# A change to a kernel

A Trainium2 kernel in raw Bass. Each change is traced through the code before it is run; then its result is given, and at the end why.

## The inputs

From the reference program:

~~~python
kernel_name = 'mk_gnn_preln_d2_gnn_r16_3212a0'
~~~

The reference program's inputs, by name, type and shape:

~~~text
x: float32 [6250, 16]
src: int32 [206250]
dst: int32 [206250]
edge_attr_16: float32 [206250, 16]
edge_type_230: int32 [206250]
L0_gnn_rel_weight: float32 [230, 16, 16]
L0_gnn_loop_weight: float32 [16, 16]
L0_gnn_rel_emb: float32 [230, 16]
L1_gnn_W_msg: float32 [16, 256]
L1_gnn_b_msg: float32 [256]
L1_gnn_W_attn: float32 [16, 256]
L1_gnn_b_attn: float32 [256]
~~~

## The kernel

This version passes the check below. Parts that the changes do not touch are left out, as marked.

~~~python
from contextlib import ExitStack
import concourse.bass as bass
from concourse import mybir
F32 = mybir.dt.float32
BF16 = mybir.dt.bfloat16
I32 = mybir.dt.int32
I16 = mybir.dt.int16
U32 = mybir.dt.uint32
ALU = mybir.AluOpType
ACT = mybir.ActivationFunctionType
AX = mybir.AxisListType
ds = bass.ds
N, D, E, R = 6250, 16, 206250, 230
PN = 125
C = N // PN
GP = 128
GC = -(-N // GP)
LASTP = N - (GC - 1) * GP
IO = D * D
BLK = 6
NBW = 8
S = BLK * NBW
MINB = 3
HALF = BLK // 2
NHW, MINH = 2 * NBW, 2 * MINB
NV = 128
# ... lines 27 to 29 left out
NW = 9 * WCH
KE = 6 * D + 4
HI, MID, LO = 0, 3 * D, 5 * D
# ... lines 33 to 35 left out
ROW = 110
NROW = E // ROW
# ... lines 38 to 43 stand in the diff
EPS = 1e-6
MIN_NORM = 1e-10
# ... lines 46 to 52 stand in the diff
            return ctx.enter_context(nc.sbuf_tensor(name, shape, dt))
        def sem(name):
            return ctx.enter_context(nc.semaphore(name))
        arena = sb("arena", [128, 2 * S * IO])
        def at(off, n, p=PN, dt=F32):
            v = arena[0:p, off:off + n]
            return v if dt is F32 else v.bitcast(dt)
# ... lines 60 to 70 left out
        src_sb = at(17300, EPP, dt=I32)
        htan6 = at(18960, C * KT // 2).bitcast(BF16).rearrange("p (c j k) -> p c j k", j=6, k=D + 1)
        winint, winpos = at(o, WCH, GC, I32), at(o + WCH, WCH, GC)
# ... lines 74 to 79 stand in the diff
            return at(o + NROW + (C + 1) * ROW + i * C * D, GC * D, GP).rearrange("p (c d) -> p c d", d=D)
# ... lines 81 to 87 stand in the diff
        tabtmp = stage[0:1, 4608:4608 + NW // 2].bitcast(I16)
        wraw, wres = stage[0:D + 1, 11100:11100 + 2 * IO], stage[0:D + 1, 11612:11612 + 2 * IO]
# ... lines 90 to 97 left out
        sl = work[0:GP, S * D:S * D + 6 * S].rearrange("p (j s) -> p j s", s=S)
        macc = work[0:GP, 0:BLK * IO].rearrange("p (s c) -> p s c", c=IO)
# ... lines 100 to 116 stand in the diff
        h2 = gtmp(4)
        lamsum = sb("lamsum", [GP, GC + 1])
        tabs = sb("tabs", [128, NW], I16)
        ident = sb("ident", [128, 128])
        identb = sb("identb", [128, 128], BF16)
        tri = sb("tri", [PN, PN])
        ones = sb("ones", [GP, GP])
# ... lines 124 to 130 stand in the diff
        iotaf = sb("iotaf", [GP, NV])
        firsts = sb("firsts", [PN, RPP])
        cnt = sb("cnt", [PN, C + 1])
        rowi = sb("rowi", [PN, C + 1], I32)
        start0 = sb("start0", [PN, C + 1])
        key = sb("key", [PN, C])
# ... lines 137 to 142 stand in the diff
        nrm = sb("nrm", [GP, 8, C])
        bstf = sb("bstf", [GP, 2])
        bst = sb("bst", [GP, 2], I32)
        rem = sb("rem", [GP, 2])
        keep = sb("keep", [GP, 2])
        keepbig = sb("keepbig", [GP, 2])
        blkidx = sb("blkidx", [GP, 2, S], I32)
# ... lines 150 to 161 stand in the diff
        psW = ctx.enter_context(nc.psum_tensor("psW", [128, 2, 1024], F32))
        psS = ctx.enter_context(nc.psum_tensor("psS", [128, 512], F32))
# ... lines 164 to 176 stand in the diff
        tgath, hgath = (m["tg0"], m["tg1"]), (m["hg0"], m["hg1"])
        block = ctx.enter_context(nc.Block())
        def bc(v, n):
            return v.unsqueeze(len(v.shape)).to_broadcast(list(v.shape) + [n])
# ... lines 181 to 183 left out
        def window(eng, k):
            v = eng.value_load(tabgn[:, ds(k, 1)], min_val=0, max_val=GC * NHW + NHW - 1)
            return v // NHW, v % NHW + 1
# ... lines 187 to 189 left out
        def _(sp):
            sp.dma_start(rec[:, :, 0:D], x.rearrange("(p c) d -> p c d", p=PN)).then_inc(m["x_in"], 16)
            sp.dma_start(dst_sb, dst.rearrange("(p e) -> p e", p=PN)).then_inc(m["dst_in"], 16)
            sp.wait_ge(m["wzero"], 1)
            sp.dma_start(relW[0:D, 0:RO].rearrange("i (r o) -> i r o", o=D), relw.rearrange("r i o -> i r o")).then_inc(m["relw_in"], 16)
            sp.dma_start(relW[D:D + 1, 0:RO], relemb.rearrange("(a r) o -> a (r o)", a=1)).then_inc(m["relw_in"], 16)
# ... lines 196 to 202 stand in the diff
            sp.wait_ge(m["rsplit"], 1)
            for j, part in enumerate((0, 1, 2, 0, 1, 0)):
                sp.dma_start(relW6[j * (D + 1):(j + 1) * (D + 1), :], rparts[:, part, :]).then_inc(m["relw6_in"], 16)
# ... lines 206 to 213 stand in the diff
                    sp.wait_ge(m["tbl_sb"], t * 8 + (4 * j + 4 + 2))
# ... lines 215 to 230 stand in the diff
            pool.memset(tri[:], 1.0).then_inc(m["init"], 1)
# ... lines 232 to 238 left out
            pool.wait_ge(m["firsts_ready"], 1)
            pool.dma_start(first_d.rearrange("(p c) -> p c", p=PN), firsts[:]).then_inc(m["firsts_dram"], 16)
# ... lines 241 to 243 left out
            for c in range(C + 1):
                pool.indirect_dma_start(out=dstblk[:, c, :], out_offset=None, in_=dst.rearrange("(r w) -> r w", w=ROW),
                                        in_offset=bass.IndirectOffsetOnAxis(ap=rowi[:, c:c + 1].bitcast(U32), axis=0)).then_inc(m["rows_in"], 16)
# ... lines 247 to 249 left out
            for c in range(C):
                pool.indirect_dma_start(out=info_d, out_offset=bass.IndirectOffsetOnAxis(ap=ranki[:, c:c + 1].bitcast(U32), axis=0),
                                        in_=rec[:, c, :], in_offset=None).then_inc(m["info_dram"], 16)
# ... lines 253 to 255 left out
            for a in (0, full // 2):
                pool.dma_start(info[:, a:a + full // 2, :],
                               info_d[a * GP:(a + full // 2) * GP, :].rearrange("(g p) w -> p g w", p=GP)).then_inc(m["info_in"], 16)
            pool.dma_start(info[0:LASTP, full, :], info_d[full * GP:N, :]).then_inc(m["info_in"], 16)
            pool.wait_ge(m["win_ready"], 16)
            pairs = pool.value_load(npair[0:1, 0:1], min_val=(GC + 1) // 2, max_val=NW // 2 - 2)
# ... lines 262 to 268 stand in the diff
            def pair_block(w, q):
                pool.wait_ge(m["bst_ready"], w + 1)
                pool.sem_inc(m["passed"], 1)
                pool.indirect_dma_start(out=blkidx[:, q, :], out_offset=None, in_=pairp_d.rearrange("(e a) -> e a", a=1),
                                        in_offset=bass.IndirectOffsetOnAxis(ap=bst[:, q:q + 1].bitcast(U32), axis=0)).then_inc(m["blk_in"], 16)
            def gather(rows, idx, q, b, n, done):
                for s in range(b * n, (b + 1) * n):
                    pool.indirect_dma_start(out=gath[:, q, s, :], out_offset=None, in_=rows,
                                            in_offset=bass.IndirectOffsetOnAxis(ap=idx[:, q, s:s + 1].bitcast(U32), axis=0)).then_inc(done[q], 16)
            pair_block(0, 0)
            with pool.Fori(0, pairs) as i:
                for q in range(2):
                    k = 2 * i + q
                    _, nh = window(pool, k)
                    pool.wait_ge(m["blk_in"], 16 * k + 16)
                    pool.wait_ge(m["l0_math"], k + 1)
                    pool.sem_inc(m["passed"], 1)
                    for b in range(MINH):
                        gather(table_d, blkidx, q, b, HALF, tgath)
                    if q:
                        pool.wait_ge(tgath[0], pool.snap(cum[0]) * (16 * HALF))
                        pool.sem_inc(m["passed"], 1)
                    else:
                        with pool.If(i > 0):
                            pool.wait_ge(tgath[1], pool.snap(cum[1]) * (16 * HALF))
                            pool.sem_inc(m["passed"], 1)
                    pair_block(k + 1, 1 - q)
                    for b in range(MINH, NHW):
                        with pool.If(nh > b):
                            gather(table_d, blkidx, q, b, HALF, tgath)
                    pool.reg_add(cum[q], cum[q], nh)
# ... lines 300 to 327 stand in the diff
                w = pool.snap(sent)
                pool.wait_ge(m["fin"], w + 1)
                pool.sem_inc(m["passed"], 1)
                with pool.If(w > 0):
                    pool.wait_ge(m["out_done"], w * 16)
                    pool.sem_inc(m["passed"], 1)
# ... lines 334 to 360 stand in the diff
        @block.tensor
        def _(pe):
# ... lines 363 to 389 left out
            nc.tensor.matmul(psS[0:PN, NV:2 * NV], tri[:], ncls, start=True, stop=True).then_inc(m["cls_ps"], 1)
# ... lines 391 to 397 left out
            pairs, nstep = steps(pe)
# ... lines 399 to 406 left out
            cumb, nhp = pe.alloc_register("cumBp"), pe.alloc_register("nhPrev")
# ... lines 408 to 414 stand in the diff
                    for j in range(8):
                        last = nc.tensor.transpose(psTb[0:KE, t % 3, j, 0:GP], efs[:, 8 * t + j, :], identb[0:GP, 0:GP])
                    last.then_inc(m["efT_ps"], 1)
# ... lines 418 to 423 left out
            def exp_sums(q, h):
                for s in range(h * HALF, (h + 1) * HALF):
                    nc.tensor.matmul(psS[0:GP, 0:IO], ident[0:GP, 0:GP], score[:, q, s, :], start=False, stop=False)
            def prod_sums(h):
# ... lines 428 to 434 stand in the diff
                for q in range(2):
                    k = 2 * i + q
                    _, nh = window(pe, k)
                    nb = blocks(nh)
                    tb, prev = pe.snap(cumb), pe.snap(nhp)
                    pe.wait_ge(m["efT_sb"], k * (S // 8) + (S // 8 + 3))
                    for h in range(NHW):
# ... lines 442 to 445 left out
                                weights(0, q, h, tb * 4)
# ... lines 447 to 457 stand in the diff
                            if h < MINH:
# ... lines 459 to 471 left out
            prev = pe.snap(nhp)
# ... lines 473 to 479 stand in the diff
            nc.scalar.activation(nrm[0:PN, 1, :], nrm[0:PN, 0, :], ACT.Sqrt).then_inc(m["std_ready"], 1)
# ... lines 481 to 483 left out
            nc.scalar.copy(rparts[:, 0, :], relW).then_inc(m["rhi_done"], 1)
            act.wait_ge(m["rres_done"], 1)
            nc.scalar.copy(rparts[:, 1, :], relW).then_inc(m["rmid_done"], 1)
# ... lines 487 to 494 left out
                        act.sem_inc(m["passed"], 1)
# ... lines 496 to 510 left out
            pairs = act.value_load(npair[0:1, 0:1], min_val=(GC + 1) // 2, max_val=NW // 2 - 2)
            with act.Fori(0, pairs) as i:
                for q in range(2):
# ... lines 514 to 517 left out
                    nc.scalar.activation(sl[:, 3, :], sl[:, 2, :], ACT.Tanh, scale=SQC).then_inc(m["th_ready"], 1)
# ... lines 519 to 522 left out
            act.wait_ge(m["hnorm"], 3)
# ... lines 524 to 552 stand in the diff
                        nc.scalar.activation(v, v, ACT.Exp).then_inc(m["exp_done"], 1)
                    with act.If(nh % 2 > 0):
                        act.wait_ge(m["sub_done"], tb + nb)
                        v = score[:, q, ds((nh - 1) // 2 * BLK, HALF), :]
                        nc.scalar.activation(v, v, ACT.Exp).then_inc(m["exp_done"], 1)
                    act.reg_add(cumb, cumb, nb)
        @block.vector
# ... lines 560 to 566 stand in the diff
            V.memset(urow[:, 0:IO], -BIG)
# ... lines 568 to 582 left out
            def tt(o, a, b, op):
                V.tensor_tensor(o, a, b, op)
                V.drain()
            def ts(o, a, s1, s2, op0, op1=None):
                if op1 is None:
                    V.tensor_scalar(o, a, s1, None, op0)
                else:
                    V.tensor_scalar(o, a, s1, s2, op0, op1)
                V.drain()
# ... lines 592 to 604 left out
            V.tensor_copy(firsts[:], dst_sb.rearrange("p (r w) -> p r w", w=ROW)[:, :, 0]).then_inc(m["firsts_ready"], 1)
# ... lines 606 to 630 left out
            V.tensor_tensor(relW, relW, rparts[:, 0, :], ALU.subtract)
# ... lines 632 to 637 stand in the diff
            V.tensor_copy(nodeid[:], nodei[:])
            V.tensor_copy(iotaf[:], iotai[:])
            V.drain()
            dve.wait_ge(m["firstrow_in"], 16)
# ... lines 642 to 645 left out
            ts(cnt[:], cnt[:], -1.0, 0.0, ALU.add, ALU.max)
# ... lines 647 to 652 stand in the diff
            V.drain()
# ... lines 654 to 725 left out
            V.tensor_copy(nidx[:, 0:GC - 1], info[:, 0:GC - 1, 2 * D + 2])
# ... lines 727 to 732 stand in the diff
            ts(col[:, 5:6], col[:, 5:6], -float(GC), None, ALU.add)
# ... lines 734 to 737 left out
            pairs, nstep = steps(dve)
# ... lines 739 to 759 left out
            deg = info[:, :, 2 * D + 1]
            def window_start(w, q, done):
                g, _ = window(dve, w)
                n = tabs[0:GP, ds(w, 1)]
                V.scalar_tensor_tensor(bstf[:, q:q + 1], n, float(S), start[:, ds(g, 1)], ALU.mult, ALU.add)
                V.scalar_tensor_tensor(rem[:, q:q + 1], n, -float(S), deg[:, ds(g, 1)], ALU.mult, ALU.add)
                V.tensor_scalar(keep[:, q:q + 1], n, 1.0, None, ALU.min)
                V.drain()
                V.tensor_scalar(keepbig[:, q:q + 1], keep[:, q:q + 1], -1.0, 2.0 * BIG, ALU.add, ALU.mult)
                V.tensor_scalar(bst[:, q:q + 1], bstf[:, q:q + 1], float(E), None, ALU.min)
                V.drain().then_inc(done, 1)
# ... lines 771 to 776 stand in the diff
                    k = 2 * i + q
                    G = gath[:, q, :, :]
                    g, nh = window(dve, k)
                    dve.reg_add(cum[q], cum[q], nh)
                    V.tensor_scalar(valid[:, q, :], iotaf[:, 0:S], rem[:, q:q + 1], None, ALU.is_lt)
                    if q:
                        dve.wait_ge(m["blk_in"], 16 * k)
                        dve.sem_inc(m["passed"], 1)
# ... lines 785 to 787 left out
                            dve.sem_inc(m["passed"], 1)
# ... lines 789 to 810 left out
                    V.tensor_tensor(numer[:, ds(g, 1), :].rearrange("p a d -> p (a d)"),
# ... lines 812 to 821 stand in the diff
            V.tensor_scalar(nrm[:, 0, 0:GC], deg[:, 0:GC], 1.0, None, ALU.max).then_inc(m["hnorm"], 1)
# ... lines 823 to 863 left out
            norm_relu(h2, xnew[:, 0:GC, :], gtmp(3), nrm[:, :, 0:GC], m["hnorm"], m["hnorm_out"], 3)
# ... lines 865 to 923 stand in the diff
                        hb = gath[:, q, ds(b * BLK + HALF * s, HALF), :]
                        V.tensor_tensor(dst_ap.rearrange("p s (i o) -> p s i o", o=D),
                                        psW[0:GP, s, 0:HALF * IO].rearrange("p (s i o) -> p s i o", i=D, o=D),
                                        bc(hb, D), ALU.mult).then_inc(m["w_free"], free)
# ... lines 928 to 930 left out
                        V.drain()
# ... lines 932 to 938 stand in the diff
                    with dve.If(odd > 0):
# ... lines 940 to 962 stand in the diff
                        for s in range(halves):
# ... lines 964 to 968 left out
                        V.tensor_tensor(pr, pr, blk.rearrange("p s c -> p (s c)"), ALU.mult).then_inc(m["q_ready"], 1)
# ... lines 970 to 972 left out
                        messages(last, 1)
# ... lines 974 to 981 stand in the diff
    import numpy as _np
# ... lines 983 to 991 left out
    scratch = [nc.dram_tensor(n, s, t, kind="Internal").ap() for n, s, t in (
# ... lines 993 to 997 left out
~~~

## The check

Each version is built for the chip and then run in the instruction-level simulator with its race detector on. The run must end, and the outputs must be finite and agree with the reference within bounds. A version can fail by a data race, a semaphore race, a deadlock, NaN or inf, wrong values, a read of memory that it has not written, or a refusal by the build. The simulator fills memory that was never written with NaN and refuses most reads of bytes that still belong to an earlier tile.

## Change 1, to the kernel above

~~~diff
--- before.py
+++ after.py
@@ -38,6 +38,9 @@
 RPP = NROW // PN
 EPP = E // PN
 INFO = 2 * D + 4
+ERP = E // PN
+ECH = 50
+CHR = ERP // ECH
 BIG = 2.0 ** 120
 CURV = 0.01
 SQC = 0.1
@@ -46,7 +49,8 @@
 BALL = 1e-5
 LN_EPS = 1e-5
 def build(nc, x, src, dst, efeat, etype, relw, loopw, relemb, wmsg, bmsg, wattn, battn, out, scratch):
-    table_d, srcp_d, pairp_d, efp_d, h2_d, first_d, info_d = scratch
+    table_d, srcp_d, pairp_d, _, h2_d, first_d, info_d = scratch
+    ef6_d = nc.dram_tensor("ef6", ((E + S) * KE,), BF16, kind="Internal").ap()
     ctx = ExitStack()
     with ctx:
         def sb(name, shape, dt=F32):
@@ -74,6 +78,9 @@
         winhot, winrel = at(o + 2 * WCH, WCH, GC), at(o + 3 * WCH, WCH, GC)
         lhs = at(21200, 3 * GP, GC).rearrange("p (j n) -> p j n", j=3)
         rec = at(22700, C * INFO).rearrange("p (c w) -> p c w", w=INFO)
+        efc = at(0, 2 * CHR * D).rearrange("p (q r d) -> p q r d", q=2, d=D)
+        efres = at(2 * CHR * D, CHR * D).rearrange("p (r d) -> p r d", d=D)
+        ef6 = at(3 * CHR * D, CHR * KE).bitcast(BF16).rearrange("p (q r k) -> p q r k", q=2, k=KE)
         def tmp(i):
             return at(o + NROW + (C + 1) * ROW + i * C * D, C * D).rearrange("p (c d) -> p c d", d=D)
         def gtmp(i):
@@ -81,7 +88,8 @@
         stage = sb("stage", [128, RING * BLK * IO + S * KE // 2 + S * GP])
         prod = stage[0:GP, 0:RING * BLK * IO]
         o2 = RING * BLK * IO
-        efs = stage[0:GP, o2:o2 + S * KE // 2].bitcast(BF16).rearrange("p (s k) -> p s k", k=KE)
+        efrow = stage[0:GP, o2:o2 + S * KE // 2].bitcast(BF16)
+        efs = efrow.rearrange("p (s k) -> p s k", k=KE)
         o2 += S * KE // 2
         efT = stage[0:KE, o2:o2 + S * GP].bitcast(BF16).rearrange("k (q s n) -> k q s n", q=2, n=GP)
         tabgn = stage[127:128, o2:o2 + NW // 2].bitcast(I16)
@@ -100,17 +108,14 @@
         def col256(j, n=1):
             return work[0:GP, BLK * IO + j * IO:BLK * IO + (j + n) * IO]
         mold, ratio = col256(0), col256(1)
-        mred = ratio
-        total = col256(2, 2).rearrange("p (a c) -> p a c", a=2)
-        mnew = col256(4, 2).rearrange("p (q c) -> p q c", q=2)
-        diff = col256(6, 2).rearrange("p (q c) -> p q c", q=2)
+        total = col256(2, 2)
+        mnew, diff = col256(4), col256(5)
         cfac = col256(8, 2).rearrange("p (q c) -> p q c", q=2)
         gath = sb("gath", [GP, 2, S, D])
         efraw = sb("efraw", [GP, 2, max(S * D, EPP // 2)])
         et_sb = efraw[0:PN, :, :].rearrange("p q n -> p (q n)")[:, 0:EPP].bitcast(I32)
         pair_sb = et_sb
-        efin = efraw[:, 0, 0:S * D].rearrange("p (s d) -> p s d", d=D)
-        efres = efraw[:, 1, 0:S * D].rearrange("p (s d) -> p s d", d=D)
+        carry = efraw[:, 0, 0:2 * IO]
         wst = sb("wst", [KE, 2 * IO], BF16)
         info = sb("info", [GP, GC + 1, INFO])
         xnew = sb("xnew", [GP, GC + 1, D])
@@ -124,7 +129,7 @@
         zero = sb("zero", [1, 512], BF16)
         urow = sb("urow", [1, 2 * IO], BF16)
         pad1 = sb("pad1", [1, D])
-        padrow = gath[0:1, 0, :, :].rearrange("p s d -> p (s d)")
+        padrow = gath[0:1, :, :, :].rearrange("p q s d -> p (q s d)")
         nodei = sb("nodei", [PN, C + 1], I32)
         nodeid = sb("nodeid", [PN, C + 1])
         iotai = sb("iotai", [GP, NV], I32)
@@ -137,6 +142,7 @@
         rank = sb("rank", [PN, C])
         ranki = sb("ranki", [PN, C], I32)
         nidx = sb("nidx", [GP, GC + 1], I32)
+        nidx1 = sb("nidx1", [GP, GC + 1], I32)
         col = sb("col", [GC, 8])
         npairf = sb("npairf", [GP, 1])
         npair = sb("npair", [GP, 1], I32)
@@ -150,12 +156,16 @@
         hidx = sb("hidx", [GP, 2, S], I32)
         valid = sb("valid", [GP, 2, S])
         wv = work[0:GP, 0:2 * WCH].rearrange("p (a n) -> p a n", a=2)
-        valid2 = sb("valid2", [GP, S])
+        winst = sb("winst", [GP, 2, 2])
+        winno = sb("winno", [GP, 2])
+        evalid = sb("evalid", [GP, S], I32)
+        ebst = sb("ebst", [GP, 2], I32)
+        erem = sb("erem", [GP, 2])
+        ekeep = sb("ekeep", [GP, 2])
+        ekeepbig = sb("ekeepbig", [GP, 2])
         npad = sb("npad", [GP, 1])
         lsum = sb("lsum", [GP, 1])
         nsum = sb("nsum", [GP, D])
-        gx = sb("gx", [GP, 2, D + 1])
-        gid = sb("gid", [GP, 2], I32)
         orow = sb("orow", [GP, 2, D])
         oidx = sb("oidx", [GP, 2], I32)
         ft = sb("ft", [GP, D])
@@ -164,13 +174,13 @@
         psT = ctx.enter_context(nc.psum_tensor("psT", [128, 12, 128], F32))
         psTb = psT[:, :, :].rearrange("p a n -> p (a n)").bitcast(BF16).rearrange("p (t s n) -> p t s n", t=3, n=128)
         names = ("x_in dst_in edges_in relw_in wts_in wzero pads_ready const var_ready std_ready htan_ready hT_ps hT_sb "
-                 "tbl_ps tbl_sb tbl_out0 tbl_out1 firsts_ready firsts_dram firstrow_in rows_ready rows_in "
-                 "cls_ready cls_ps pair_ready pair_out srcp_out efp_out pad_out "
+                 "srcp_ready tbl_ps tbl_sb tbl_out0 tbl_out1 firsts_ready firsts_dram firstrow_in rows_ready rows_in "
+                 "cls_ready cls_ps pair_ready pair_out srcp_out pad_out efc_in0 efc_in1 ef6_split ef6_out0 ef6_out1 "
                  "loop_ready rhi_done rres_done rmid_done rsplit relw6_in rec_ready info_dram info_in deg_T plan_col plan_ps "
                  "win_ready win_hot win_ps "
                  "passed tab_ready wraw_in wsplit win_iota loop_n loop_t "
                  "bst_ready blk_in tg0 tg1 l0_math n2_ready th_ready hnorm hnorm_out h2_ready h2_out "
-                 "bst1_ready src_in ef_in idx_ready hi_done res_done mid_done lo_done valid_in "
+                 "keep_ready src_in ef_in valid_in mold_ready tot_done carry_done "
                  "hg0 hg1 h_free efT_ps efT_sb w_ready w_free d_ready c_ready "
                  "sub_done exp_done q_ready q_free sum_done sum_read fin out_done init").split()
         m = {n: sem("s_" + n) for n in names}
@@ -196,7 +206,6 @@
             sp.dma_start(relW[0:D, RO:RO + D], loopw).then_inc(m["relw_in"], 16)
             sp.dma_start(src_sb, src.rearrange("(p e) -> p e", p=PN)).then_inc(m["edges_in"], 16)
             sp.dma_start(et_sb, etype.rearrange("(p e) -> p e", p=PN)).then_inc(m["edges_in"], 16)
-            sp.dma_start(srcp_d[0:E].rearrange("(a b) -> a b", b=250), src.rearrange("(a b) -> a b", b=250)).then_inc(m["srcp_out"], 16)
             for j, (wt, bias) in enumerate(((wattn, battn), (wmsg, bmsg))):
                 sp.dma_start(wraw[0:D, j * IO:(j + 1) * IO], wt).then_inc(m["wraw_in"], 16)
                 sp.dma_start(wraw[D:D + 1, j * IO:(j + 1) * IO], bias.rearrange("(a c) -> a c", a=1)).then_inc(m["wraw_in"], 16)
@@ -206,8 +215,12 @@
             sp.wait_ge(m["pads_ready"], 1)
             sp.dma_start(srcp_d[E:E + S].rearrange("(a b) -> a b", a=1), padrow[:, 0:S].bitcast(I32)).then_inc(m["pad_out"], 16)
             sp.dma_start(pairp_d[E:E + S].rearrange("(a b) -> a b", a=1), padrow[:, 0:S].bitcast(I32)).then_inc(m["pad_out"], 16)
-            sp.dma_start(efp_d[E * D:(E + S) * D].rearrange("(a b) -> a b", a=1), padrow).then_inc(m["pad_out"], 16)
-            sp.dma_start(h2_d[N:N + 1, :], pad1[:]).then_inc(m["pad_out"], 16)
+            for a in range(2):
+                sp.dma_start(ef6_d[E * KE + a * (S * KE // 2):E * KE + (a + 1) * (S * KE // 2)].rearrange("(a b) -> a b", a=1),
+                             padrow[:, 0:S * KE // 4].bitcast(BF16)).then_inc(m["pad_out"], 16)
+            sp.dma_start(h2_d[0:1, :], pad1[:]).then_inc(m["pad_out"], 16)
+            sp.wait_ge(m["srcp_ready"], 1)
+            sp.dma_start(srcp_d[0:E].rearrange("(p e) -> p e", p=PN), src_sb).then_inc(m["srcp_out"], 16)
             rows = table_d.rearrange("(p c r) d -> p c (r d)", p=PN, c=C)
             with sp.Fori(0, C // 2) as t:
                 for j in range(2):
@@ -215,16 +228,34 @@
                     for a, b in ((0, 112), (112, PN)):
                         sp.dma_start(rows[a:b, ds(2 * t + j, 1), :].rearrange("p a n -> p (a n)"),
                                      tbl[a:b, j, :]).then_inc(m[f"tbl_out{j}"], 16)
-            sp.dma_start(efp_d[0:E * D].rearrange("(a b) -> a b", b=1375),
-                         efeat.rearrange("e d -> (e d)").rearrange("(a b) -> a b", b=1375)).then_inc(m["efp_out"], 16)
             sp.wait_ge(m["wsplit"], 1)
             for j, part in enumerate((0, 1, 2, 0, 1, 0)):
                 sp.dma_start(wst[j * D:(j + 1) * D, :], wparts[0:D, part, :]).then_inc(m["wts_in"], 16)
             for part in range(3):
                 sp.dma_start(wst[6 * D + part:6 * D + part + 1, :], wparts[D:D + 1, part, :]).then_inc(m["wts_in"], 16)
             sp.dma_start(wst[KE - 1:KE, :], urow[:]).then_inc(m["wts_in"], 16)
-            sp.wait_ge(m["efp_out"], 16)
             sp.wait_ge(m["wts_in"], 16 * 10)
+            sp.wait_ge(m["tbl_out0"], 2 * 16 * (C // 2))
+            sp.wait_ge(m["tbl_out1"], 2 * 16 * (C // 2))
+            efrows = efeat.rearrange("(p c r) d -> p c (r d)", p=PN, c=ECH)
+            ef6rows = ef6_d[0:E * KE].rearrange("(p c n) -> p c n", p=PN, c=ECH)
+            def chunk_in(c, j):
+                sp.dma_start(efc[:, j, :, :].rearrange("p r d -> p (r d)"), efrows[:, c, :]).then_inc(m[f"efc_in{j}"], 16)
+            for j in range(2):
+                chunk_in(j, j)
+            def chunk_out(rows, j):
+                sp.dma_start(rows, ef6[:, j, :, :].rearrange("p r k -> p (r k)")).then_inc(m[f"ef6_out{j}"], 16)
+            with sp.Fori(0, ECH // 2 - 1) as t:
+                for j in range(2):
+                    sp.wait_ge(m["ef6_split"], t * 2 + (j + 1))
+                    chunk_out(ef6rows[:, ds(2 * t + j, 1), :].rearrange("p a n -> p (a n)"), j)
+                    sp.dma_start(efc[:, j, :, :].rearrange("p r d -> p (r d)"),
+                                 efrows[:, ds(2 * t + (j + 2), 1), :].rearrange("p a n -> p (a n)")).then_inc(m[f"efc_in{j}"], 16)
+            for j in range(2):
+                sp.wait_ge(m["ef6_split"], ECH - 1 + j)
+                chunk_out(ef6rows[:, ECH - 2 + j, :], j)
+            for j in range(2):
+                sp.wait_ge(m[f"ef6_out{j}"], 16 * (ECH // 2))
         @block.gpsimd
         def _(pool):
             pool.memset(ident[:], 0.0).then_inc(m["init"], 1)
@@ -262,7 +293,7 @@
             pool.wait_ge(m["tbl_out0"], 2 * 16 * (C // 2))
             pool.wait_ge(m["tbl_out1"], 2 * 16 * (C // 2))
             pool.wait_ge(m["pair_out"], 16)
-            pool.wait_ge(m["pad_out"], 16 * 4)
+            pool.wait_ge(m["pad_out"], 16 * 5)
             cum = [pool.alloc_register("cumP0"), pool.alloc_register("cumP1")]
             for r in cum:
                 pool.reg_mov(r, 0)
@@ -300,28 +331,53 @@
             pool.wait_ge(m["blk_in"], pairs * 32 + 16)
             pool.sem_inc(m["passed"], 1)
             pool.wait_ge(m["srcp_out"], 16)
-            pool.wait_ge(m["efp_out"], 16)
-            def edge_block(w, q, first=False):
-                pool.wait_ge(m["bst1_ready"], w + 1)
-                if not first:
-                    pool.wait_ge(m["res_done"], w)
+            pool.wait_ge(m["ef6_out0"], 16 * (ECH // 2))
+            pool.wait_ge(m["ef6_out1"], 16 * (ECH // 2))
+            G = nc.gpsimd
+            def edge_start(w, q):
+                g, _ = window(pool, w)
+                G.tensor_copy(winst[:, q, :].unsqueeze(1), info[:, ds(g, 1), 2 * D:2 * D + 2])
+                G.tensor_copy(winno[:, q:q + 1], tabs[0:GP, ds(w, 1)])
+                G.drain()
+                G.tensor_scalar(erem[:, q:q + 1], winno[:, q:q + 1], -float(S), winst[:, q, 1:2], ALU.mult, ALU.add)
+                G.tensor_scalar(winst[:, q, 0:1], winno[:, q:q + 1], float(S), winst[:, q, 0:1], ALU.mult, ALU.add)
+                G.tensor_scalar(ekeep[:, q:q + 1], winno[:, q:q + 1], 1.0, None, ALU.min)
+                G.drain()
+                G.tensor_scalar(ekeepbig[:, q:q + 1], ekeep[:, q:q + 1], -1.0, 2.0 * BIG, ALU.add, ALU.mult)
+                G.tensor_scalar(ebst[:, q:q + 1], winst[:, q, 0:1], float(E), None, ALU.min)
+                G.drain().then_inc(m["keep_ready"], 1)
+            def src_block(q):
+                pool.indirect_dma_start(out=blkidx[:, q, :], out_offset=None, in_=srcp_d.rearrange("(e a) -> e a", a=1),
+                                        in_offset=bass.IndirectOffsetOnAxis(ap=ebst[:, q:q + 1].bitcast(U32), axis=0)).then_inc(m["src_in"], 16)
+            def edge_rows(q):
+                pool.indirect_dma_start(out=efrow, out_offset=None, in_=ef6_d.rearrange("(e k) -> e k", k=KE),
+                                        in_offset=bass.IndirectOffsetOnAxis(ap=ebst[:, q:q + 1].bitcast(U32), axis=0)).then_inc(m["ef_in"], 16)
+            def edge_ids(w, q):
+                pool.wait_ge(m["src_in"], 16 * w + 16)
                 pool.sem_inc(m["passed"], 1)
-                off = bass.IndirectOffsetOnAxis(ap=bst[:, q:q + 1].bitcast(U32), axis=0)
-                pool.indirect_dma_start(out=blkidx[:, q, :], out_offset=None, in_=srcp_d.rearrange("(e a) -> e a", a=1),
-                                        in_offset=off).then_inc(m["src_in"], 16)
-                pool.indirect_dma_start(out=efraw[:, 0, 0:S * D], out_offset=None, in_=efp_d.rearrange("(e d) -> e d", d=D),
-                                        in_offset=off).then_inc(m["ef_in"], 16)
-            edge_block(0, 0, first=True)
+                G.tensor_scalar(evalid[:], iotaf[:, 0:S], erem[:, q:q + 1], None, ALU.is_lt)
+                G.drain()
+                G.tensor_tensor(hidx[:, q, :], blkidx[:, q, :], evalid[:], ALU.mult)
+                G.drain()
+            def edge_valid(w, q):
+                pool.wait_ge(m["ef_in"], 16 * w + 16)
+                pool.sem_inc(m["passed"], 1)
+                G.tensor_scalar(efs[:, :, KE - 1], iotaf[:, 0:S], erem[:, q:q + 1], None, ALU.is_ge)
+                G.drain().then_inc(m["valid_in"], 1)
+            def carry_over(w, q):
+                pool.wait_ge(m["tot_done"], w + 1)
+                pool.wait_ge(m["c_ready"], w + 1)
+                G.tensor_tensor(carry.rearrange("p (a c) -> p a c", a=2), total.rearrange("p (a c) -> p a c", a=2),
+                                cfac[:, q, :].unsqueeze(1).to_broadcast([GP, 2, IO]), ALU.mult).then_inc(m["carry_done"], 1)
+            edge_start(0, 0)
+            src_block(0)
+            edge_rows(0)
             pool.wait_ge(m["h2_ready"], 1)
             for c in range(GC):
-                pool.indirect_dma_start(out=h2_d, out_offset=bass.IndirectOffsetOnAxis(ap=nidx[:, c:c + 1].bitcast(U32), axis=0),
-                                        in_=h2[:, c, :], in_offset=None, bounds_check=N - 1, oob_is_err=False).then_inc(m["h2_out"], 16)
-            def residue(w):
-                pool.wait_ge(m["hi_done"], w + 1)
-                nc.gpsimd.tensor_tensor(efres, efin, efs[:, :, HI:HI + D], ALU.subtract).then_inc(m["res_done"], 1)
-            def last_part(w):
-                pool.wait_ge(m["mid_done"], w + 1)
-                nc.gpsimd.tensor_tensor(efs[:, :, LO:LO + D], efres, efs[:, :, MID:MID + D], ALU.subtract).then_inc(m["lo_done"], 1)
+                pool.indirect_dma_start(out=h2_d, out_offset=bass.IndirectOffsetOnAxis(ap=nidx1[:, c:c + 1].bitcast(U32), axis=0),
+                                        in_=h2[:, c, :], in_offset=None, bounds_check=N, oob_is_err=False).then_inc(m["h2_out"], 16)
+            edge_ids(0, 0)
+            edge_valid(0, 0)
             sent = pool.alloc_register("sent")
             pool.reg_mov(sent, 0)
             def scatter(q):
@@ -334,27 +390,52 @@
                 pool.indirect_dma_start(out=out, out_offset=bass.IndirectOffsetOnAxis(ap=oidx[:, q:q + 1].bitcast(U32), axis=0),
                                         in_=orow[:, q, :], in_offset=None, bounds_check=N - 1, oob_is_err=False).then_inc(m["out_done"], 16)
                 pool.reg_add(sent, sent, 1)
+            for r in cum:
+                pool.reg_mov(r, 0)
             pool.wait_ge(m["h2_out"], 16 * GC)
             with pool.Fori(0, pairs) as i:
                 for q in range(2):
                     k = 2 * i + q
                     _, nh = window(pool, k)
-                    pool.wait_ge(m["idx_ready"], k + 1)
                     pool.wait_ge(m["h_free"], k + 1)
                     pool.sem_inc(m["passed"], 1)
-                    residue(k)
-                    edge_block(k + 1, 1 - q)
                     for b in range(MINH):
                         gather(h2_d, hidx, q, b, HALF, hgath)
-                        if b == MINH // 2 - 1:
-                            last_part(k)
+                        if b == 1:
+                            pool.wait_ge(m["mold_ready"], k + 1)
+                            pool.sem_inc(m["passed"], 1)
+                            edge_start(k + 1, 1 - q)
+                            src_block(1 - q)
+                        if b == 2:
+                            if q:
+                                edge_valid(k, q)
+                            else:
+                                with pool.If(i > 0):
+                                    edge_valid(k, q)
                     for b in range(MINH, NHW):
                         with pool.If(nh > b):
                             gather(h2_d, hidx, q, b, HALF, hgath)
+                    if q:
+                        pool.wait_ge(hgath[0], pool.snap(cum[0]) * (16 * HALF))
+                        pool.sem_inc(m["passed"], 1)
+                    else:
+                        with pool.If(i > 0):
+                            pool.wait_ge(hgath[1], pool.snap(cum[1]) * (16 * HALF))
+                            pool.sem_inc(m["passed"], 1)
+                    pool.reg_add(cum[q], cum[q], nh)
+                    edge_ids(k + 1, 1 - q)
+                    pool.wait_ge(m["efT_ps"], k * (S // 8) + (S // 8))
+                    pool.sem_inc(m["passed"], 1)
+                    edge_rows(1 - q)
+                    if q:
+                        carry_over(k - 1, 0)
+                    else:
+                        with pool.If(i > 0):
+                            carry_over(k - 1, 1)
                     with pool.If(i > 0):
                         scatter(q)
-            residue(2 * pairs)
-            last_part(2 * pairs)
+            edge_valid(2 * pairs, 0)
+            carry_over(2 * pairs - 1, 1)
             for q in range(2):
                 scatter(q)
             pool.wait_ge(m["out_done"], pairs * 32)
@@ -408,7 +489,6 @@
             pe.reg_mov(cumb, 0)
             pe.reg_mov(nhp, 0)
             def transposes(w):
-                pe.wait_ge(m["lo_done"], w + 1)
                 pe.wait_ge(m["valid_in"], w + 1)
                 for t in range(S // 8):
                     pe.wait_ge(m["efT_sb"], w * (S // 8) + (t + 1))
@@ -428,7 +508,9 @@
                 for s in range(HALF):
                     c0 = (h % (2 * RING) * HALF + s) * IO
                     nc.tensor.matmul(psS[0:GP, IO:2 * IO], ident[0:GP, 0:GP], prod[:, c0:c0 + IO], start=False, stop=False)
-            def close_sums():
+            def close_sums(w):
+                pe.wait_ge(m["carry_done"], w + 1)
+                nc.tensor.matmul(psS[0:GP, :], ident[0:GP, 0:GP], carry, start=False, stop=False)
                 nc.tensor.matmul(psS[0:GP, :], zero[:, 0:GP], zero[:], start=False, stop=True).then_inc(m["sum_done"], 1)
             transposes(0)
             with pe.Fori(0, pairs) as i:
@@ -447,11 +529,11 @@
                         with pe.If(prev > h):
                             exp_sums(1 - q, h)
                     with pe.If(prev > 0):
-                        close_sums()
+                        close_sums(k - 1)
                     for h in range(2):
                         weights(IO, q, h, tb * 4 + nb * 2)
                     transposes(k + 1)
-                    pe.wait_ge(m["sum_read"], k + 1)
+                    pe.wait_ge(m["tot_done"], k + 1)
                     nc.tensor.matmul(psS[0:GP, :], zero[:, 0:GP], zero[:], start=True, stop=False)
                     for b in range(NBW):
                         for h in range(2 * b + 2, min(2 * b + 4, NHW)):
@@ -473,7 +555,7 @@
             for h in range(NHW):
                 with pe.If(prev > h):
                     exp_sums(1, h)
-            close_sums()
+            close_sums(2 * pairs - 1)
         @block.scalar
         def _(act):
             act.wait_ge(m["var_ready"], 1)
@@ -524,29 +606,31 @@
             nc.scalar.activation(nrm[:, 1, 0:GC], nrm[:, 0, 0:GC], ACT.Sqrt).then_inc(m["hnorm_out"], 1)
             cumb = act.alloc_register("cumBa")
             act.reg_mov(cumb, 0)
-            def split(w):
-                act.wait_ge(m["ef_in"], 16 * w + 16)
-                nc.scalar.copy(efs[:, :, HI:MID].rearrange("p s (t d) -> p s t d", d=D),
-                               efin.unsqueeze(2).to_broadcast([GP, S, 3, D])).then_inc(m["hi_done"], 1)
-                act.wait_ge(m["res_done"], w + 1)
-                nc.scalar.copy(efs[:, :, MID:LO].rearrange("p s (t d) -> p s t d", d=D),
-                               efres.unsqueeze(2).to_broadcast([GP, S, 2, D])).then_inc(m["mid_done"], 1)
             def copies(w, q):
                 for t in range(S // 8):
                     act.wait_ge(m["efT_ps"], w * (S // 8) + (t + 1))
                     nc.scalar.copy(efT[:, q, 8 * t:8 * t + 8, 0:GP], psTb[0:KE, t % 3, :, 0:GP]).then_inc(m["efT_sb"], 1)
-            split(0)
+            act.wait_ge(m["d_ready"], 1)
             copies(0, 0)
             with act.Fori(0, pairs) as i:
                 for q in range(2):
                     k = 2 * i + q
-                    split(k + 1)
-                    copies(k + 1, 1 - q)
+                    act.wait_ge(m["keep_ready"], k + 1)
+                    nc.scalar.activation(mold, mnew, ACT.Identity, bias=ekeepbig[:, q:q + 1],
+                                         scale=ekeep[:, q:q + 1]).then_inc(m["mold_ready"], 1)
                     _, nh = window(act, k)
                     nb = blocks(nh)
                     tb = act.snap(cumb)
-                    act.wait_ge(m["d_ready"], k + 1)
-                    nc.scalar.activation(cfac[:, q, :], diff[:, q, :], ACT.Exp).then_inc(m["c_ready"], 1)
+                    act.wait_ge(m["d_ready"], k + 2)
+                    nc.scalar.activation(cfac[:, q, :], diff, ACT.Exp).then_inc(m["c_ready"], 1)
+                    if q:
+                        act.wait_ge(m["sum_read"], k + 1)
+                        nc.scalar.copy(total, psS[0:GP, :]).then_inc(m["tot_done"], 1)
+                    else:
+                        with act.If(i > 0):
+                            act.wait_ge(m["sum_read"], k + 1)
+                            nc.scalar.copy(total, psS[0:GP, :]).then_inc(m["tot_done"], 1)
+                    copies(k + 1, 1 - q)
                     with act.Fori(0, nh // 2) as b:
                         act.wait_ge(m["sub_done"], tb + b + 1)
                         v = score[:, q, ds(b * BLK, BLK), :]
@@ -560,7 +644,7 @@
         def _(dve):
             V = nc.vector
             for name, n in (("tbl_sb", 2), ("l0_math", 2), ("h_free", 2), ("efT_sb", 3), ("w_free", 2), ("q_free", RING),
-                            ("sum_read", 1)):
+                            ("sum_read", 1), ("tot_done", 1), ("mold_ready", 1)):
                 dve.sem_inc(m[name], n)
             V.memset(relW[:, RO:RO + D], 0.0)
             V.drain().then_inc(m["wzero"], 1)
@@ -632,6 +716,8 @@
             V.drain().then_inc(m["rres_done"], 1)
             dve.wait_ge(m["edges_in"], 32)
             V.scalar_tensor_tensor(pair_sb, src_sb, float(R), et_sb, ALU.mult, ALU.add).then_inc(m["pair_ready"], 1)
+            V.drain()
+            V.tensor_scalar(src_sb, src_sb, 1.0, None, ALU.add).then_inc(m["srcp_ready"], 1)
             dve.wait_ge(m["rmid_done"], 1)
             V.tensor_tensor(rparts[:, 2, :], relW, rparts[:, 1, :], ALU.subtract)
             V.drain().then_inc(m["rsplit"], 1)
@@ -647,6 +733,7 @@
             V.tensor_copy(rowi[:], cnt[:]).then_inc(m["rows_ready"], 1)
             dve.wait_ge(m["hT_ps"], (C + 7) // 8)
             dve.wait_ge(m["rows_in"], 16 * (C + 1))
+            dve.wait_ge(m["srcp_out"], 16)
             tt(less, dstblk, bc(nodeid[:], ROW), ALU.is_lt)
             row_sum(start0[:], less)
             V.scalar_tensor_tensor(start0[:], cnt[:], float(ROW), start0[:], ALU.mult, ALU.add)
@@ -727,6 +814,9 @@
             V.tensor_copy(nidx[:, GC - 1:GC + 1], npad[:, :].to_broadcast([GP, 2]))
             V.drain()
             V.tensor_copy(nidx[0:LASTP, GC - 1:GC], info[0:LASTP, GC - 1, 2 * D + 2:2 * D + 3])
+            V.drain()
+            V.tensor_scalar(nidx1[:], nidx[:], 1.0, None, ALU.add)
+            V.tensor_scalar(info[:, :, 2 * D + 3], info[:, :, 2 * D + 1], 1.0, None, ALU.min)
             ts(col[:, 5:6], nodeid[0:GC, 0:1], 1.0 / C, None, ALU.mult)
             ts(col[:, 5:6], col[:, 5:6], MAGIC, None, ALU.add)
             ts(col[:, 5:6], col[:, 5:6], -MAGIC, None, ALU.add)
@@ -771,6 +861,22 @@
             cum = [dve.alloc_register("cumV0"), dve.alloc_register("cumV1")]
             for r in cum:
                 dve.reg_mov(r, 0)
+            def split_chunk(t, j):
+                dve.wait_ge(m[f"efc_in{j}"], t * 16 + 16)
+                raw = efc[:, j, :, :]
+                V.tensor_copy(ef6[:, j, :, HI:MID].rearrange("p r (t d) -> p r t d", d=D),
+                              raw.unsqueeze(2).to_broadcast([PN, CHR, 3, D]))
+                V.drain()
+                tt(efres, raw, ef6[:, j, :, HI:HI + D], ALU.subtract)
+                V.tensor_copy(ef6[:, j, :, MID:LO].rearrange("p r (t d) -> p r t d", d=D),
+                              efres.unsqueeze(2).to_broadcast([PN, CHR, 2, D]))
+                V.drain()
+                V.tensor_tensor(ef6[:, j, :, LO:LO + D], efres, ef6[:, j, :, MID:MID + D], ALU.subtract)
+                V.drain().then_inc(m["ef6_split"], 1)
+            dve.wait_ge(m["tbl_out0"], 2 * 16 * (C // 2))
+            dve.wait_ge(m["tbl_out1"], 2 * 16 * (C // 2))
+            V.memset(ef6[:, :, :, 6 * D:6 * D + 3], 1.0)
+            V.memset(ef6[:, :, :, KE - 1:KE], 0.0)
             window_start(0, 0, m["bst_ready"])
             with dve.Fori(0, pairs) as i:
                 for q in range(2):
@@ -812,10 +918,13 @@
                                     numer[:, ds(g, 1), :].rearrange("p a d -> p (a d)"), nsum[:], ALU.add)
                     V.tensor_tensor(lamsum[:, ds(g, 1)], lamsum[:, ds(g, 1)], lsum[:], ALU.add)
                     V.drain()
+                    with dve.If(i < ECH // 2):
+                        with dve.If(i > 0):
+                            dve.wait_ge(m[f"ef6_out{q}"], i * 16)
+                            dve.sem_inc(m["passed"], 1)
+                        split_chunk(i, q)
             dve.wait_ge(m["blk_in"], pairs * 32 + 16)
             dve.sem_inc(m["passed"], 1)
-            window_start(0, 0, m["bst1_ready"])
-            window_start(1, 1, m["bst1_ready"])
             A, B, T = gtmp(0), gtmp(1), gtmp(2)
             X0, Y = info[:, 0:GC, 0:D], info[:, 0:GC, D:2 * D]
             n0, n1, n2, n3, n4, n5 = (nrm[:, j, 0:GC] for j in (2, 3, 4, 5, 6, 7))
@@ -865,59 +974,43 @@
             V.drain().then_inc(m["h2_ready"], 1)
             V.memset(mnew, 0.0)
             V.memset(total, 0.0)
-            V.drain()
+            V.drain().then_inc(m["d_ready"], 1)
             sent = dve.alloc_register("sentV")
             dve.reg_mov(sent, 0)
             cumb, cumh = dve.alloc_register("cumBv"), dve.alloc_register("cumHv")
-            dve.reg_mov(cumb, 0)
-            dve.reg_mov(cumh, 0)
-            for r in cum:
+            code, gprev = dve.alloc_register("codeV"), dve.alloc_register("gPrevV")
+            for r in cum + [cumb, cumh, gprev]:
                 dve.reg_mov(r, 0)
-            def edge_ids(w, q):
-                dve.wait_ge(m["src_in"], 16 * w + 16)
-                ts(valid[:, q, :], iotaf[:, 0:S], rem[:, q:q + 1], None, ALU.is_lt)
-                V.scalar_tensor_tensor(valid2[:], blkidx[:, q, :], -float(N), valid[:, q, :], ALU.add, ALU.mult)
-                V.drain()
-                V.tensor_scalar(hidx[:, q, :], valid2[:], float(N), None, ALU.add)
-                V.drain().then_inc(m["idx_ready"], 1)
-            def edge_valid(w, q):
-                V.tensor_copy(efs[:, :, 6 * D:6 * D + 3], bc(valid[:, q, :], 3))
-                V.tensor_scalar(efs[:, :, KE - 1], valid[:, q, :], -1.0, 1.0, ALU.mult, ALU.add)
-                V.drain().then_inc(m["valid_in"], 1)
-            def finish(q, n):
-                dve.wait_ge(m["c_ready"], n)
-                tt(total, total, cfac[:, q, :].unsqueeze(1).to_broadcast([GP, 2, IO]), ALU.mult)
+            def next_code(k):
+                dve.reg_mov(code, dve.value_load(tabgn[:, ds(k, 1)], min_val=0, max_val=GC * NHW + NHW - 1))
+            def finish(q, n, k):
                 dve.wait_ge(m["sum_done"], n)
-                V.tensor_tensor(total, total, psS[0:GP, :].rearrange("p (a c) -> p a c", a=2), ALU.add)
+                V.reciprocal(ratio, psS[0:GP, 0:IO])
+                if k is not None:
+                    next_code(k)
+                V.drain()
+                V.tensor_tensor(ratio, ratio, psS[0:GP, IO:2 * IO], ALU.mult)
                 V.drain().then_inc(m["sum_read"], 1)
-                V.reciprocal(ratio, total[:, 0, :])
-                V.drain()
-                tt(ratio, ratio, total[:, 1, :], ALU.mult)
                 row_sum(ft[:], ratio.rearrange("p (i o) -> p o i", o=D))
-                V.scalar_tensor_tensor(orow[:, q, :], ft[:], gx[:, q, D:D + 1], gx[:, q, 0:D], ALU.mult, ALU.add)
-                V.tensor_copy(oidx[:, q:q + 1], gid[:, q:q + 1])
+                g = dve.snap(gprev, min_val=0, max_val=GC)
+                V.scalar_tensor_tensor(orow[:, q, :], ft[:], info[:, ds(g, 1), 2 * D + 3],
+                                       xnew[:, ds(g, 1), :].rearrange("p a d -> p (a d)"), ALU.mult, ALU.add)
+                V.tensor_copy(oidx[:, q:q + 1], nidx[:, ds(g, 1)])
                 V.drain().then_inc(m["fin"], 1)
             def row_free():
                 dve.reg_add(sent, sent, 16)
                 dve.wait_ge(m["out_done"], dve.snap(sent))
                 dve.sem_inc(m["passed"], 1)
-            edge_ids(0, 0)
-            edge_valid(0, 0)
+            next_code(0)
             with dve.Fori(0, pairs) as i:
                 for q in range(2):
                     k = 2 * i + q
-                    edge_ids(k + 1, 1 - q)
-                    g, nh = window(dve, k)
+                    v = dve.snap(code, min_val=0, max_val=GC * NHW + NHW - 1)
+                    g, nh = v // NHW, v % NHW + 1
                     nb = blocks(nh)
                     last, odd = (nh - 1) // 2, nh % 2
                     tb, th = dve.snap(cumb), dve.snap(cumh)
                     dve.reg_add(cum[q], cum[q], nh)
-                    V.tensor_scalar(mold, mnew[:, 1 - q, :], keep[:, q:q + 1], keepbig[:, q:q + 1], ALU.mult, ALU.add)
-                    V.tensor_copy(gx[:, q, 0:D], xnew[:, ds(g, 1), :].rearrange("p a d -> p (a d)"))
-                    V.tensor_scalar(gx[:, q, D:D + 1], deg[:, ds(g, 1)], 1.0, None, ALU.min)
-                    V.tensor_copy(gid[:, q:q + 1], nidx[:, ds(g, 1)])
-                    V.drain()
-                    window_start(k + 2, q, m["bst1_ready"])
                     dve.wait_ge(hgath[q], dve.snap(cum[q]) * (16 * HALF))
                     def times_h(dst_ap, b, s, at0, free=1):
                         dve.wait_ge(m["w_ready"], at0 + (s + 1))
@@ -932,7 +1025,6 @@
                     scores(0)
                     scores(1)
                     V.tensor_tensor(macc, score[:, q, 0:BLK, :], score[:, q, BLK:2 * BLK, :], ALU.max)
-                    edge_valid(k + 1, 1 - q)
                     with dve.Fori(2, nh // 2) as b:
                         scores(b)
                         V.tensor_tensor(macc, macc, score[:, q, ds(b * BLK, BLK), :], ALU.max)
@@ -940,23 +1032,28 @@
                         scores(last, 1)
                         V.tensor_tensor(macc[:, 0:HALF, :], macc[:, 0:HALF, :], score[:, q, ds(last * BLK, HALF), :], ALU.max)
                     V.drain()
-                    V.tensor_reduce(mred, macc.rearrange("p s c -> p c s"), AX.X, ALU.max)
+                    tt(macc[:, 0:HALF, :], macc[:, 0:HALF, :], macc[:, HALF:BLK, :], ALU.max)
+                    dve.wait_ge(m["mold_ready"], k + 2)
+                    V.tensor_tensor(macc[:, 0, :], macc[:, 0, :], macc[:, 1, :], ALU.max)
+                    V.tensor_tensor(macc[:, 2, :], macc[:, 2, :], mold, ALU.max)
                     V.drain()
-                    tt(mnew[:, q, :], mred, mold, ALU.max)
-                    V.tensor_tensor(diff[:, q, :], mold, mnew[:, q, :], ALU.subtract).then_inc(m["d_ready"], 1)
+                    tt(mnew, macc[:, 0, :], macc[:, 2, :], ALU.max)
+                    V.tensor_tensor(diff, mold, mnew, ALU.subtract).then_inc(m["d_ready"], 1)
                     if q:
                         with dve.If(i > 0):
                             row_free()
-                        finish(0, k)
+                        finish(0, k, k + 1)
                     else:
                         with dve.If(i > 1):
                             row_free()
                         with dve.If(i > 0):
-                            finish(1, k)
+                            finish(1, k, k + 1)
+                        with dve.Else():
+                            next_code(1)
                     def messages(b, halves=2):
                         n = halves * HALF
                         blk = score[:, q, ds(b * BLK, n), :]
-                        V.tensor_tensor(blk, blk, mnew[:, q, :].unsqueeze(1).to_broadcast([GP, n, IO]),
+                        V.tensor_tensor(blk, blk, mnew.unsqueeze(1).to_broadcast([GP, n, IO]),
                                         ALU.subtract).then_inc(m["sub_done"], 1)
                         dve.wait_ge(m["q_free"], tb + b + 1)
                         par = (b % RING) * (BLK * IO)
@@ -974,8 +1071,9 @@
                     V.drain().then_inc(m["h_free"], 1)
                     dve.reg_add(cumb, cumb, nb)
                     dve.reg_add(cumh, cumh, nh)
+                    dve.reg_mov(gprev, g)
             row_free()
-            finish(1, pairs * 2)
+            finish(1, pairs * 2, None)
 _INS = ["x", "src", "dst", "edge_attr_16", "edge_type_230", "L0_gnn_rel_weight", "L0_gnn_loop_weight", "L0_gnn_rel_emb",
         "L1_gnn_W_msg", "L1_gnn_b_msg", "L1_gnn_W_attn", "L1_gnn_b_attn"]
 def kernel(**inputs):
~~~

### Trace

1. Hunks in order.
 - Constants: ERP=1650, ECH=50, CHR=33. `ef6_d` is new DRAM of (E+S)*KE bf16; `efp_d` is dropped.
 - Arena views: `efc` 0..1056, `efres` 1056..1584, `ef6` 1584..4884. `efrow` is the flat `efs`.
 - `mnew` and `diff` become single, `total` flat, `carry` lies in `efraw`, `padrow` doubles.
 - New small tiles: `nidx1`, `winst`, `winno`, `evalid`, `ebst`, `erem`, `ekeep`, `ekeepbig`.
 - SP: pads in five DMAs, `srcp_d` from `src_sb`, chunk loop over `efc`/`ef6`.
 - Pool: window starts, ids, validity and `carry_over` move here.
 - PE: carry matmul in `close_sums`; waits on `tot_done`.
 - ACT: `mold`, `cfac`, `total`, `copies`; the split goes.
 - DVE: `src+1`, `nidx1`, a flag in info column 35, chunk splitting, new `finish`, prefetched `code`.

2. Arena. Do chunk buffers overlap live data? SP waits for both `tbl_out` counts, and DVE does so before `V.memset(ef6...)`. The offsets `o` and `tbl` are in left-out lines, so other tenants of 0..4884 cannot be listed. In layer 1 `score` is written after `hgath`, whose gathers Pool issues after both `ef6_out` counts reach 400. That orders the last chunk store before `score`.

3. Chunk pipeline. Trip t=0: `efc_in0`=16, split makes `ef6_split`=1, SP stores and loads chunk 2 into slot 0, already read. DVE at i=1,q=0 waits `ef6_out0`>=16, so slot 0 has left. Middle i=12: wait 192, twelve stores. SP runs 24 trips, loading up to chunk 2*23+3=49, then stores chunks 48 and 49. DVE splits under `i < ECH // 2`, which needs pairs>=25; Pool declares `min_val=(GC + 1) // 2` = 25 with GC=49. All 50 are split. One load per `efc_in` semaphore is in flight at a time, as the Trainium skill's DMA page advises: one semaphore per in-flight slot.

4. Row content: 48+32+16 columns, three ones, one flag: KE=100. Pad: two halves of 2400 bf16; `padrow[:, 0:1200]` of 1536 floats. The pad count is srcp, pairp, two ef6, h2 = 5, matching `16 * 5`. The padrow fill is left out. A start is capped at E, so 48 rows end at E+S.

5. Does dropping the mask on bias columns alter results? An invalid edge now carries data, bias and flag 1, which picks the `urow` row holding -2^120; smaller terms are absorbed in fp32. Its exponential is 0 wherever a valid edge exists, and a node of degree 0 is multiplied by the info column 35 value 0.

6. Indices shift by one: `src_sb`+1 after a drain behind the pair computation, `nidx1`, `h2_d[0:1]` as pad, bound N. `hidx = blkidx * evalid` gives 0 for invalid edges; integers stay below 2^24. `srcp_out` is awaited by DVE before `less`, and SP issues that store before the table loop, after `rsplit` and `pads_ready`. The increment of `pads_ready` is left out; `rsplit` precedes the DVE wait.

7. Pool slots. `edge_start(k+1,1-q)` overwrites `ekeep[1-q]`, read by ACT at k-1. `mold_ready` starts at 1, so `>= k+1` means ACT iterations 0..k-1 are done. `ebst[1-q]` was read by DMAs of window k-1, whose `src_in` and `ef_in` were awaited in `edge_ids` and `edge_valid`. `hidx[1-q]` is rewritten after all k-1 gathers: at k=1 the wait is cum[0]*48. `efs` is refilled only after `efT_ps >= 6k+6`, all transposes of window k. Each Pool chain has drains between its dependent instructions and before the indirect DMA that reads its indices, so the skill's GpSimd warning about cores does not bite.

8. mold/mnew. ACT at k reads `mnew` of k-1: its previous iteration waited `d_ready >= k+1`, counting the initial one plus windows 0..k-1. DVE rewrites `mnew` after `mold_ready >= k+2`, so that read is over. `diff` is rewritten at k+1 after `mold_ready >= k+3`, which follows ACT's Exp of k in its strict FIFO. At keep=0 the result is -2^121 and the factor exp gives 0; everything stays finite.

9. psS and total. Is the bank hit by two engines? DVE finishes its reads before the drain that raises `sum_read`; ACT copies after `sum_read >= k+1`; PE's `start=True` waits `tot_done >= k+1`. At k=0 the count 1 is the initial one; at k=1, ACT's first copy makes 2. No two engines share the bank. `carry_over(w)` reads total after `tot_done >= w+1`; ACT's next copy at w+1 follows `sum_read` w+2, thus `sum_done` w+1, thus `carry_done` w+1. `carry` is rewritten only after `tot_done >= w+2`, later than PE's read. `cfac[q]` of w+2 is behind ACT's `sum_read >= w+2` of iteration w+1, which implies `carry_done` w+1.

10. Is there a cycle? PE iteration k needs `carry_done` k from Pool iteration k, which needs `tot_done` k and `c_ready` k from ACT k-1, which needs DVE's finish in iteration k-1 and PE's `close_sums(k-2)`. PE's `transposes(k+1)` needs `edge_valid(k+1)` in Pool iteration k+1: `h_free >= k+2` means DVE windows through k-1 (initial 2), and `mold_ready >= k+2` means ACT's mold of k. DVE k-1 needs PE sums of k-1, which precede PE iteration k. ACT's exponentials of k wait for `copies(k+1)`; those transposes need only the above and `sum_read` k+1, raised before DVE's messages of k. The dependence descends.

11. Last trips, k=2p-1. PE's `transposes(2p)` wants `valid_in` 2p+1: Pool supplies it after its loop. `carry_over(2p-1,1)` needs `tot_done` 2p: 1 plus copies at 1..2p-1. PE's final `close_sums(2p-1)` then feeds `finish(1, 2p, None)`. Counts agree.

12. Registers. `v = dve.snap(code)` fixes the window before `next_code(k+1)`; `gprev` is set at iteration end, so finish at k writes window k-1's node. At k=0 `dve.Else()` loads code 1. Operand legality: Pool touches only SBUF; DVE reads one PSUM tensor per instruction; the carry matmul is 128 by 512 into one bank.

13. Early `edge_rows(0)` writes `efs`, which overlaps `tabtmp`, if RING is 3. It follows `ef6_out`, hence SP's `wts_in` 160 and the whole layer-0 loop. SBUF growth is a few hundred bytes.

14. Weighing: no certain fault appears. The riskiest access is ACT's copy of psS beside PE's next start, closed by `pe.wait_ge(m["tot_done"], k + 1)`. Residual doubt lies in left-out aliases of the arena and in info column 35. A pass is expected.

Verdict before the run: it passes the check (chance of passing: 81 in 100).

### Result

The version passed the check. It also gave the right result on a Trainium2 chip.

## Why change 1 passed

A near version failed with a data race:

~~~text
PsumBankConflict: PSUM bank conflict (core 0): Activation READ(psS) and the earlier DVE READ(psS) both use PSUM bank 4, partitions 0-31, and nothing orders them: the earlier instruction is DVE instruction #1715 and engine Activation is only synchronized with DVE instructions through #1714.
Prior Instruction I-5331 : DVE Reciprocal wait:S[s_sum_done]>=R[DVE_tmp_5327] out=[dt.float32@work_set+1792:[[4096, 128], [1, 256]]] in=[dt.float32@psS_set:[[512, 128], [1, 256]]] 
Current Instruction I-3884 : ACT TensorCopy wait:S[s_sum_done]>=R[Activation_tmp_3743] out=[dt.float32@work_set+2048:[[4096, 128], [1, 512]]] in=[dt.float32@psS_set:[[512, 128], [1, 512]]]  update:S[s_tot_done]++1
~~~

From that version to this one:

~~~diff
--- before.py
+++ after.py
@@ -355,4 +355,5 @@
             def edge_ids(w, q):
                 pool.wait_ge(m["src_in"], 16 * w + 16)
+                pool.sem_inc(m["passed"], 1)
                 G.tensor_scalar(evalid[:], iotaf[:, 0:S], erem[:, q:q + 1], None, ALU.is_lt)
                 G.drain()
@@ -361,4 +362,5 @@
             def edge_valid(w, q):
                 pool.wait_ge(m["ef_in"], 16 * w + 16)
+                pool.sem_inc(m["passed"], 1)
                 G.tensor_scalar(efs[:, :, KE - 1], iotaf[:, 0:S], erem[:, q:q + 1], None, ALU.is_ge)
                 G.drain().then_inc(m["valid_in"], 1)
@@ -402,4 +404,5 @@
                         if b == 1:
                             pool.wait_ge(m["mold_ready"], k + 1)
+                            pool.sem_inc(m["passed"], 1)
                             edge_start(k + 1, 1 - q)
                             src_block(1 - q)
@@ -423,4 +426,5 @@
                     edge_ids(k + 1, 1 - q)
                     pool.wait_ge(m["efT_ps"], k * (S // 8) + (S // 8))
+                    pool.sem_inc(m["passed"], 1)
                     edge_rows(1 - q)
                     if q:
@@ -530,5 +534,4 @@
                         weights(IO, q, h, tb * 4 + nb * 2)
                     transposes(k + 1)
-                    pe.wait_ge(m["sum_read"], k + 1)
                     pe.wait_ge(m["tot_done"], k + 1)
                     nc.tensor.matmul(psS[0:GP, :], zero[:, 0:GP], zero[:], start=True, stop=False)
@@ -622,9 +625,9 @@
                     nc.scalar.activation(cfac[:, q, :], diff, ACT.Exp).then_inc(m["c_ready"], 1)
                     if q:
-                        act.wait_ge(m["sum_done"], k)
+                        act.wait_ge(m["sum_read"], k + 1)
                         nc.scalar.copy(total, psS[0:GP, :]).then_inc(m["tot_done"], 1)
                     else:
                         with act.If(i > 0):
-                            act.wait_ge(m["sum_done"], k)
+                            act.wait_ge(m["sum_read"], k + 1)
                             nc.scalar.copy(total, psS[0:GP, :]).then_inc(m["tot_done"], 1)
                     copies(k + 1, 1 - q)
~~~

The easiest place to break was the new second reader of `psS`. The change makes DVE's `finish` read it (`V.reciprocal(ratio, psS[0:GP, 0:IO])`, then the multiply) and ACT copy all 512 columns into `total`. Before the change only DVE read these sums.

In the near version ACT waited `act.wait_ge(m["sum_done"], k)`, the same event as DVE's Reciprocal. The message names that pair: both wait on `s_sum_done`, both read bank 4, and nothing orders them.

Here ACT waits `act.wait_ge(m["sum_read"], k + 1)`. `sum_read` starts at 1 and rises on the drain after DVE's second `psS` read, so the finish in iteration k brings it to k+1. ACT copies after DVE has finished with the bank.

PE's `start=True` then needs only `pe.wait_ge(m["tot_done"], k + 1)`: the copy behind that count already waited for `sum_read`, so the near version's separate PE wait on `sum_read` became redundant.

The deciding rule is in the message and on a skill page: two engines may not access one PSUM bank and quadrant at once. The Trainium skill's PSUM page measured ScalarE-read with VectorE-read on trn2 raising `PSUM_COLLISION`, with mostly wrong data read. The near version on a chip: not run.

The trace in hindsight. The forecast was right. Step 9 decided it: DVE's reads end before `sum_read`, then ACT copies, then PE restarts. Step 14 called ACT against PE the riskiest pair; the near run failed on ACT against DVE, which step 9 had closed.

Step 7: "means ACT iterations 0..k-1 are done" is false; of iteration k-1, `mold_ready >= k+1` shows only the mold activation, the first in the iteration. That suffices for `ekeep`.

Step 13, "growth is a few hundred bytes": counted by contents alone, 448 bytes of new tiles less 336 for `valid2`, `gx` and `gid` give 112 per partition.

Steps 2, 4, 6 and 13 leaned on left-out lines (arena offsets, pad fill, `pads_ready`, RING). The pass settles those doubts for this run.

To carry over. When a change gives a PSUM bank a second reading engine, check that it is ordered after the first reader's completion, not only after the producer's: on trn2 two engines reading one bank and quadrant at once collide.
